# A change to a kernel

A Trainium2 kernel in raw Bass. Each change is traced through the code before it is run; then its result is given, and at the end why.

## The inputs

From the reference program:

~~~python
kernel_name = 'mk_adj_ffn_d1_adj_512_3ea8b1'
~~~

The reference program's inputs, by name, type and shape:

~~~text
x: float32 [128, 64, 512]
adj: float32 [64, 64]
L0_gnn_w_qkv: float32 [512, 1536]
L0_gnn_w_proj: float32 [512, 512]
L0_gnn_b_proj: float32 [512]
L0_gnn_ln_gamma: float32 [512]
L0_gnn_ln_beta: float32 [512]
L0_ffn_gfc1_w: float32 [512, 512]
L0_ffn_gfc1_b: float32 [512]
L0_ffn_gfc2_w: float32 [8, 512]
L0_ffn_gfc2_b: float32 [8]
L0_ffn_W1: float32 [2048, 512]
L0_ffn_b1: float32 [2048]
L0_ffn_W2: float32 [512, 2048]
L0_ffn_b2: float32 [512]
L0_ffn_ln_g: float32 [512]
L0_ffn_ln_b: float32 [512]
L0_ffn_tv_W1: float32 [8, 2048, 512]
L0_ffn_tv_b1: float32 [8, 2048]
L0_ffn_tv_W2: float32 [8, 512, 2048]
L0_ffn_tv_b2: float32 [8, 512]
L0_ffn_tv_ln_g: float32 [8, 512]
L0_ffn_tv_ln_b: float32 [8, 512]
~~~

## The kernel

This version passes the check below. Parts that the changes do not touch are left out, as marked.

~~~python
from contextlib import ExitStack
import concourse.bass as bass
import numpy as np
from concourse import mybir
P = 128
GRAPHS, NODES, D = 128, 64, 512
F, E, H = 2048, 8, 8
HD = D // H
TOK = GRAPHS * NODES
KD = D // P
EPS = 1e-5
LN_MERGE = 0.03
# ... lines 13 to 21 left out
GB = 32
GROUPS = GRAPHS // GB
GT = GB * NODES
PR = GT // P
FT = F // P
# ... lines 27 to 33 left out
def wait_apart(eng, sem, value, met, met_value):
    if not isinstance(value, int):
        value = eng.to_reg(value)
        eng.wait_ge(met, met_value)
    eng.wait_ge(sem, value)
# ... lines 39 to 47 left out
class Step:
    def __init__(self, j, par):
        self.j, self.par = j, par
        self.n = 2 * j + par
    def __add__(self, k):
        q = self.par + k
        return Step(self.j + q // 2, q % 2)
    def exists(self):
        return not isinstance(self.n, int) or self.n >= 0
ST = 256
NST = TOK // ST
TI = ST // P
# ... lines 60 to 62 left out
def attend(nc, t, keep):
    gate_sum = keep["gate_sum"]
    ident = keep["ident"]
    with ExitStack() as ctx:
        def sb(name, shape, dt=F32):
            return ctx.enter_context(nc.sbuf_tensor(name, shape, dt))
        def sem(name):
            return ctx.enter_context(nc.semaphore(name))
# ... lines 71 to 74 left out
        bproj = sb("bproj", [P, D])
        gamma = sb("gamma", [P, D])
        beta = sb("beta", [P, D])
# ... lines 78 to 80 left out
        x_in = sb("x_in", [P, 2, TI, D])
        x_res = sb("x_res", [P, TI, D])
# ... lines 83 to 93 left out
        o2 = sb("o2", [P, TI, D])
        ln = sb("ln", [P, TI, D])
        x1 = sb("x1", [P, TI, D])
        n2 = sb("n2", [P, TI, D])
        n2T = sb("n2T", [P, KD, ST])
# ... lines 99 to 102 left out
        st_x, ag_x, rs_x = sb("st_x", [P, TI, 6]), sb("ag_x", [P, TI, 2]), sb("rs_x", [P, TI])
        ve_x = sb("ve_x", [P, TI])
        st_y, ag_y, rs_y = sb("st_y", [P, 2 * TI, 6]), sb("ag_y", [P, 2 * TI, 2]), sb("rs_y", [P, 2 * TI])
        ve_y = sb("ve_y", [P, 2 * TI])
        ps_x = ctx.enter_context(nc.psum_tensor("ps_x", [P, 4, 512], F32))
# ... lines 108 to 113 stand in the diff
        x_emptied = sem("x_emptied")
        y_emptied_act, y_emptied_dve = sem("y_emptied_act"), sem("y_emptied_dve")
        z_emptied = sem("z_emptied")
        gate_summed = sem("gate_summed")
        n1_ready, var_x, rstd_x = sem("n1_ready"), sem("var_x"), sem("rstd_x")
        shifted, exp_done, inv_ready, probs_ready = sem("shifted"), sem("exp_done"), sem("inv_ready"), sem("probs_ready")
        var_y, rstd_y = sem("var_y"), sem("rstd_y")
        x1_ready, n2_ready = sem("x1_ready"), sem("n2_ready")
        x1_stored, n2_stored, n2T_stored = sem("x1_stored"), sem("n2_stored"), sem("n2T_stored")
# ... lines 123 to 135 left out
        XU, YU, ZU = 8, 10, 4
        Y_ORDER = ["S0", "S1", "P0a", "P0b", "O0", "P1a", "P1b", "R0", "O1", "R1"]
        Y_DVE = [u[0] in "SR" for u in Y_ORDER]
        NDVE = sum(Y_DVE)
        def yi(name):
            return Y_ORDER.index(name)
        def y_free(pe, s, k, needed=None):
            if needed is not None:
# ... lines 144 to 146 left out
                pe.wait_ge(y_emptied_act, s.n * (YU - NDVE) + rank)
# ... lines 148 to 154 left out
            if Y_DVE[prev]:
                wait_apart(pe, y_emptied_dve, ps.n * NDVE + rank, consts_in, 16 * NCONST)
            else:
                wait_apart(pe, y_emptied_act, ps.n * (YU - NDVE) + rank, consts_in, 16 * NCONST)
        def bank_y(k):
            return ps_y[:, k % 2, :]
        def act_rank(name):
            return sum(1 for i in range(yi(name) + 1) if not Y_DVE[i])
        def dve_rank(name):
            return sum(1 for i in range(yi(name) + 1) if Y_DVE[i])
        xt = t["x"].rearrange("(s i p) d -> s p i d", i=TI, p=P)
        x1t = t["x1"].rearrange("(s i p) d -> s p i d", i=TI, p=P)
        n2t = t["n2"].rearrange("(s i p) d -> s p i d", i=TI, p=P)
        n2Tt = t["n2T"].rearrange("k p (s c) -> s p k c", c=ST)
        def tile_of(dram, s):
            return dram[bass.ds(s.n, 1)].rearrange("s p i d -> (s p) i d")
        def run(engine, body, before, after):
            before()
            body(Step(0, 0), True, True)
            body(Step(0, 1), True, True)
            with engine.Fori(1, NST // 2 - 1) as j:
                body(Step(j, 0), True, True)
                body(Step(j, 1), True, True)
            body(Step(NST // 2 - 1, 0), True, False)
            body(Step(NST // 2 - 1, 1), False, False)
            after()
        NCONST = 9
        with nc.Block() as block:
            @block.sync
            def _(sp):
                def load_x(s):
                    q = s + (-2)
                    if q.exists():
                        sp.wait_ge(n1_ready, q.n + 1)
                    sp.dma_start(x_in[:, s.par], tile_of(xt, s)).then_inc(x_loaded[s.par], 16)
                def load_whole(s, m):
                    for src, at, n in ((t[f"tvW{m + 1}"], 0, CUT_E), (t[f"W{m + 1}"], CUT_E, CUT_B)):
                        src = src.rearrange("(s p c) -> s p c", p=P, c=n)
                        sp.dma_start(whole[:, m, at:at + n], src[bass.ds(s.n, 1)].rearrange("s p c -> (s p) c")
                                     ).then_inc(whole_in[m], 16)
                def store_parts(s, m):
                    wait_apart(sp, low_cut[m], s.n + 1, zero_set, 1)
                    for c in range(PAIRS):
                        sp.dma_start(rows_e[m][bass.ds(c * E * BLOCKS_E + s.n, 1)].rearrange("a h p c -> (a h) p c"),
                                     part[T_PART[c]][:, m, 0:CUT_E]).then_inc(parts_stored[m], 16)
                    for k in range(3):
# ... lines 201 to 206 stand in the diff
                        sp.dma_start(dst[:], t[src].rearrange("(k p) n -> p k n", p=P)).then_inc(consts_in, 16)
                    sp.dma_start(gfc1_b[:], t["gfc1_b"]).then_inc(consts_in, 16)
                    for dst, src in ((bproj, "bproj"), (gamma, "gamma"), (beta, "beta")):
                        sp.dma_start(dst[:], t[src].partition_broadcast(P)).then_inc(consts_in, 16)
                    for h in range(2):
                        sp.dma_start(adj[64 * h:64 * h + 64, :], t["adj"]).then_inc(consts_in, 16)
                    load_x(Step(0, 1))
                    for m in range(2):
                        load_whole(Step(0, 0), m)
                    sp.wait_ge(zero_set, 1)
                    for m in (1, 2):
                        for row in range(KROWS):
                            if row % HALF >= BASE_ROW + 3:
                                dst = t[f"s{m}"][row * HROW:(row + 1) * HROW].rearrange("(p a c) -> p a c", p=P, c=512)
                                sp.dma_start(dst, zero[:].unsqueeze(1).broadcast_to([P, dst.shape[1], 512])
                                             ).then_inc(zero_stored, 16)
# ... lines 223 to 247 stand in the diff
                    sp.wait_ge(zero_stored, 16 * 2 * 2 * (HALF - BASE_ROW - 3))
                    for m in range(2):
                        sp.wait_ge(parts_stored[m], STORES * NST)
                run(sp, body, before, after)
            @block.tensor
            def _(pe):
                def x_fill(s, k):
# ... lines 255 to 257 left out
                    elif q.exists():
# ... lines 259 to 277 left out
                def y_fill(s, name):
# ... lines 279 to 294 left out
                    elif name[0] == "P":
                        odd = int(name[2] == "b")
                        pe.wait_ge(probs_ready, 2 * s.n + odd + 1)
# ... lines 298 to 310 left out
                    last.then_inc(y_filled, 1)
                def z_fill(s, k):
                    if not s.exists():
                        return
                    q, prev = (s, k - 2) if k >= 2 else (s + (-1), k + 2)
                    if k == 2:
                        pe.wait_ge(z_emptied, ZU * s.n + 2)
                    elif q.exists():
                        pe.wait_ge(z_emptied, ZU * q.n + prev + 1)
                    bank = ps_z[:, k % 2, :]
                    if k < 2:
                        pe.wait_ge(n2_ready, TI * s.n + k + 1)
                        for c in range(KD):
                            last = pe.transpose(bank[:, c * P:(c + 1) * P], n2[:, k, c * P:(c + 1) * P], ident[:])
                    else:
                        for m in range(2):
                            ch = 2 * (k - 2) + m
                            for c in range(KD):
                                last = pe.matmul(bank[:, m * ST:(m + 1) * ST], gfc1[:, c, ch * P:(ch + 1) * P],
                                                 n2T[:, c, :], start=(c == 0), stop=(c == KD - 1))
                    last.then_inc(z_filled, 1)
                def before():
                    pe.wait_ge(consts_in, 16 * NCONST)
                    for k in range(XU):
                        x_fill(Step(0, 0), k)
                def body(s, has_x, has_l):
                    z = s + (-1)
                    def x(k):
                        if has_x:
# ... lines 340 to 365 stand in the diff
                run(pe, body, before, after)
            @block.scalar
            def _(act):
                def x_empty(s, k):
                    act.wait_ge(x_filled, XU * s.n + k + 1)
                    bank = ps_x[:, k % 4, :]
                    if k < 2:
                        dst = n1T[:, :, k * P:(k + 1) * P]
                        src = bank.rearrange("p (c n) -> p c n", n=P)
                    elif k < 6:
                        dst = qkT[:, s.par, 2 * (k - 2):2 * (k - 2) + 2, :]
                        src = bank.rearrange("p (c n) -> p c n", n=ST)
                    else:
                        dst, src = v[:, s.par, k - 6, :], bank
                    nc.scalar.activation(dst, src, ACT.Copy).then_inc(x_emptied, 1)
                def y_empty(s, name):
                    k, i = yi(name), int(name[1])
                    act.wait_ge(y_filled, YU * s.n + k + 1)
                    src = bank_y(k).rearrange("p (c n) -> p c n", n=P)
# ... lines 385 to 389 left out
                    nc.scalar.activation(dst, src, ACT.Copy).then_inc(y_emptied_act, 1)
                def exponent(s, i):
                    act.wait_ge(shifted, TI * s.n + i + 1)
                    nc.scalar.activation(scores[:, i], scores[:, i], ACT.Exp).then_inc(exp_done, 1)
                def z_empty(s, k):
                    if not s.exists():
                        return
                    q = s + (-1)
                    act.wait_ge(z_filled, ZU * s.n + k + 1)
                    bank = ps_z[:, k % 2, :]
                    if k < 2:
                        if k == 0 and q.exists():
                            act.wait_ge(n2T_stored, 16 * (q.n + 1))
                        nc.scalar.activation(n2T[:, :, k * P:(k + 1) * P], bank.rearrange("p (c n) -> p c n", n=P),
                                             ACT.Copy).then_inc(z_emptied, 1)
                        return
                    if q.exists():
                        act.wait_ge(gate_summed, 2 * q.n + k - 1)
                    for m in range(2):
                        ch = 2 * (k - 2) + m
                        last = nc.scalar.activation(gate_h[:, k - 2, m, :], bank[:, m * ST:(m + 1) * ST], ACT.Relu,
                                                    bias=gfc1_b[:, ch:ch + 1])
                    last.then_inc(z_emptied, 1)
                def cut_high(s, m):
                    act.wait_ge(whole_in[m], 32 * (s.n + 1))
                    q = s + (-1)
                    if q.exists():
                        act.wait_ge(parts_stored[m], STORES * (q.n + 1))
                    nc.scalar.activation(part[0][:, m, :], whole[:, m, :], ACT.Copy).then_inc(high_cut[m], 1)
                def cut_mid(s, m):
                    act.wait_ge(high_off[m], s.n + 1)
                    nc.scalar.activation(part[1][:, m, :], whole[:, m, :], ACT.Copy).then_inc(mid_cut[m], 1)
                def before():
                    act.wait_ge(consts_in, 16 * NCONST)
                    for k in range(XU):
                        x_empty(Step(0, 0), k)
                def body(s, has_x, has_l):
                    z = s + (-1)
# ... lines 428 to 435 stand in the diff
                    exponent(s, 0)
# ... lines 437 to 464 stand in the diff
                        count[0] += 1
                        ins.then_inc(dve_link, 1)
                        if by_stats:
                            wait_apart(dve, dve_link, base + count[0], consts_in, 16 * NCONST)
                        else:
                            dve.wait_ge(dve_link, base + count[0])
                    return link, count
                def normalise(s, base):
                    link, count = linker(base)
                    q = s + (-1)
                    dve.wait_ge(x_loaded[s.par], 16 * (s.j + 1))
                    for i in range(TI):
                        last = nc.vector.bn_stats(st_x[:, i, :], x_in[:, s.par, i, :])
                    link(last, True)
# ... lines 479 to 483 left out
                    nc.vector.tensor_scalar(ve_x[:], ag_x[:, :, 1], EPS, None, ALU.add).then_inc(var_x, 1)
# ... lines 485 to 492 left out
                def softmax_shift(s, i, link):
                    q = s + (-1)
                    dve.wait_ge(y_filled, YU * s.n + yi(f"S{i}") + 1)
                    if q.exists():
                        dve.wait_ge(probs_ready, 2 * q.n + i + 1)
                    nc.vector.scalar_tensor_tensor(
                        out=scores[:, i], in0=bank_y(yi(f"S{i}")).rearrange("p (h m) -> p h m", h=H),
                        scalar=float(HD) ** -0.5, in1=mask[:].unsqueeze(1).broadcast_to([P, H, NODES]),
                        op0=ALU.mult, op1=ALU.add).then_inc(y_emptied_dve, 1)
                    dve.wait_ge(y_emptied_dve, NDVE * s.n + dve_rank(f"S{i}"))
# ... lines 503 to 506 left out
                def softmax_total(s, i, link):
                    dve.wait_ge(exp_done, TI * s.n + i + 1)
                    link(nc.vector.tensor_reduce(total[:, i, :], scores[:, i], AX.X, ALU.add))
                    nc.vector.reciprocal(inv[:, i, :], total[:, i, :]).then_inc(inv_ready, 1)
                def gate_total(s, k):
                    if not s.exists():
                        return
                    dve.wait_ge(z_emptied, ZU * s.n + k + 1)
                    nc.vector.tensor_reduce(
                        gate_sum[:, 2 * (k - 2):2 * (k - 2) + 2, bass.ds(4 * s.n, 4)],
                        gate_h[:, k - 2].rearrange("p m (b n) -> p m b n", n=NODES), AX.X,
                        ALU.add).then_inc(gate_summed, 1)
                def norm(s, i, which, src, link):
                    c = 2 * i + which
                    q = s + (-1)
                    link(nc.vector.bn_stats(st_y[:, c, :], src), True)
                    link(nc.vector.bn_aggr(ag_y[:, c, :], st_y[:, c, :]))
                    if q.exists():
                        dve.wait_ge(rstd_y, 4 * q.n + c + 1)
# ... lines 526 to 547 stand in the diff
                    nc.vector.tensor_scalar(n2[:, i, :], x1[:, i, :], mean, rstd, ALU.subtract,
                                            ALU.mult).then_inc(n2_ready, 1)
                def take_high(s, m):
# ... lines 551 to 553 left out
                def cut_low(s, m):
                    dve.wait_ge(mid_cut[m], s.n + 1)
                    nc.vector.tensor_tensor(part[2][:, m, :], whole[:, m, :], part[1][:, m, :],
                                            ALU.subtract).then_inc(low_cut[m], 1)
                def before():
# ... lines 559 to 561 left out
                    dve.wait_ge(consts_in, 16 * NCONST)
                    nc.vector.tensor_scalar(mask[:], adj[:], 0.0, NEG, ALU.is_equal, ALU.mult).then_inc(consts_set, 1)
                    dve.wait_ge(consts_set, 3)
# ... lines 565 to 592 stand in the diff
            def _(pool):
                def power_x(s):
                    pool.wait_ge(var_x, s.n + 1)
                    if (s + (-1)).exists():
                        pool.wait_ge(n1_ready, s.n)
                    nc.gpsimd.tensor_tensor(rs_x[:], ve_x[:], power[:], ALU.pow).then_inc(rstd_x, 1)
                def scale(s, i):
                    q = s + (-1)
                    pool.wait_ge(inv_ready, TI * s.n + i + 1)
                    if q.exists():
                        pool.wait_ge(y_filled, YU * q.n + yi("P1" + "ab"[i]) + 1)
                    for g in range(2):
                        r = slice(g * NODES, (g + 1) * NODES)
                        for tile in range(TI):
# ... lines 607 to 609 left out
                                inv[r, i, hs].unsqueeze(2).broadcast_to([NODES, H // 2, NODES]), ALU.mult)
                    last.then_inc(probs_ready, 1)
                def power_y(s, c):
# ... lines 613 to 630 stand in the diff
            return ctx.enter_context(nc.sbuf_tensor(name, shape, dt))
        def sem(name):
            return ctx.enter_context(nc.semaphore(name))
# ... lines 634 to 642 left out
        lnp = sb("lnp", [E, 2, D])
# ... lines 644 to 650 left out
        with nc.Block() as block:
            @block.sync
            def _(sp):
                def load(dst, src):
                    sp.dma_start(dst, src).then_inc(loaded, 16)
                    nload[0] += 1
                sp.wait_ge(cleared, 3)
# ... lines 658 to 674 left out
            def _(dve):
# ... lines 676 to 679 left out
                count = [0]
                def link(ins):
                    count[0] += 1
                    ins.then_inc(cut, 1)
                    dve.wait_ge(cut, count[0])
# ... lines 685 to 714 left out
            def _(pe):
# ... lines 716 to 730 left out
def feed(nc, t, keep):
    gblk, g9, b1m, lnw, ident = keep["gblk"], keep["g9"], keep["b1m"], keep["lnw"], keep["ident"]
    tvb2 = keep["tvb2"]
    with ExitStack() as ctx:
        def sb(name, shape, dt=F32):
            return ctx.enter_context(nc.sbuf_tensor(name, shape, dt))
        def sem(name):
            return ctx.enter_context(nc.semaphore(name))
# ... lines 739 to 741 left out
        acc = sb("acc", [P, PR, D])
        pieces = sb("pieces", [KROWS, 4, PIECE], BF16)
        hid = sb("hid", [P, PR, P])
        hT = sb("hT", [P, GT])
# ... lines 746 to 753 stand in the diff
        ps_m = ctx.enter_context(nc.psum_tensor("ps_m", [P, 2, 1024], F32))
        ps_w = ctx.enter_context(nc.psum_tensor("ps_w", [P, 4, 512], F32))
        nT_loaded = sem("nT_loaded")
# ... lines 757 to 759 left out
        work = sem("work")
        work_act, work_dve = sem("work_act"), sem("work_dve")
        g_ready, b_ready, gtok_ready = sem("g_ready"), sem("b_ready"), sem("gtok_ready")
# ... lines 763 to 769 stand in the diff
        FIRST = ["La0", "La1", "Lb0", "T0", "T1", "Lb1", "T2", "T3"]
        INIT, NL1, NL2 = PR, len(FIRST), 16
        PER_T = NL1 + NL2
        PER_G = INIT + FT * PER_T
        DVE_G = INIT + FT * NL2
        CREDIT = 4
        UNITS = 4 * FT
        KEPT = 1
        def first_index(g, f, k):
            start = 0 if isinstance(f, int) and f == 0 else INIT + f * PER_T
            return g * PER_G + start + k + 1
        def second_index(g, f, k):
            return g * PER_G + INIT + f * PER_T + NL1 + k + 1
        def init_index(g, i):
            return g * PER_G + NL1 + i + 1
        def all_groups(engine, group):
            group(0, True, False)
            with engine.Fori(1, GROUPS - 1) as g:
                group(g, False, False)
            group(GROUPS - 1, False, True)
# ... lines 790 to 798 stand in the diff
                def unit(u, src, at):
                    for k in range(4):
                        sp.wait_ge(merged, 8 * u + 2 * k + 2)
                        sp.dma_start(pieces[:, k, :], src[bass.ds(at + k, 1)].rearrange("a p c -> (a p) c")
                                     ).then_inc(piece_in[k], 16)
                with sp.Fori(0, GROUPS) as g:
                    with sp.Fori(0, FT) as f:
# ... lines 806 to 811 left out
            def _(pe):
# ... lines 813 to 831 left out
                def free_first(g, f, k):
                    before = dve_base(g, f) - (INIT if isinstance(f, int) and f == 0 else 0)
                    pe.wait_ge(work_dve, before - 4 + k + 1)
# ... lines 835 to 853 left out
                def second_graphs(g, f, cd, q):
                    k = 8 * cd + q
                    if k >= 4:
                        pe.wait_ge(work_dve, dve_base(g, f) + k - 4 + 1)
                    elif isinstance(f, int) and f == 0:
                        pe.wait_ge(work_dve, dve_base(g, f) - 4 + k + 1)
# ... lines 860 to 867 left out
                def second_bias(g):
                    for i in range(INIT):
                        if i < 4:
                            pe.wait_ge(work_act, act_base(g, 0) + 4 + i + 1)
                        else:
                            pe.wait_ge(work_dve, CREDIT + g * DVE_G + i - 4 + 1)
                        pe.wait_ge(gtok_ready, g * INIT + i + 1)
                        pe.matmul(ps_w[:, i % 4, :], gtok[:, i % 2, :], tvb2[:], start=True, stop=True
                                  ).then_inc(work, 1)
# ... lines 877 to 913 left out
                def group(g, first, last):
                    wait_apart(pe, nT_loaded, 16 * (g + 1), power_set, 1)
# ... lines 916 to 924 left out
            def keep(eng, copy, u, second, s, q, done):
                eng.wait_ge(merged, 8 + 8 * u + q + 1)
                bank = ps_m[:, q % 2, :]
                if second:
                    src = bank.rearrange("p (r h b) -> p b h r", r=16, h=2)
                    dst = slot[:, s, :].rearrange("p (b h r) -> p b h r", b=GB, h=2)[:, :, :, 16 * q:16 * q + 16]
                    last = copy(dst, src)
                else:
                    for m in range(2):
                        c = 2 * (q % 2) + m
                        src = bank[:, 512 * m:512 * (m + 1)].rearrange("p (r h b) -> p b h r", r=8, h=2)
# ... lines 936 to 940 left out
            def _(act):
# ... lines 942 to 964 left out
                def gates_of(g, is_first):
                    if not is_first:
                        act.wait_ge(merged, 8 + 8 * UNITS * g)
                    nc.scalar.activation(gnow[:].rearrange("p (h b) -> p h b", b=GB).unsqueeze(1),
                                         gblk[0:KROWS, bass.ds(g, 1)], ACT.Copy).then_inc(g_ready, 1)
# ... lines 970 to 1005 left out
                def group(g, first, last):
# ... lines 1007 to 1010 left out
                    if last:
                        act.wait_ge(shift_ready, GROUPS)
# ... lines 1013 to 1019 left out
            def _(dve):
                LINKS = 2 + PR
                def copy(dst, src):
                    return nc.vector.tensor_copy(dst, src)
                def keep_dve(u, second, s, q):
                    keep(dve, copy, u, second, s, q, kept_dve)
                def add_second(g, f, cd, q):
                    k = 8 * cd + q
                    if q % 4 == 0:
                        dve.wait_ge(work_dve, CREDIT + g * DVE_G + INIT + f * NL2 + k - 4)
                    dve.wait_ge(work, second_index(g, f, k))
# ... lines 1031 to 1037 stand in the diff
                        for h in range(2):
                            last = nc.vector.tensor_copy(
                                gtok[:, i % 2, h * NODES:(h + 1) * NODES],
                                g9[:, bass.ds(g * GB + 2 * i + h, 1)].broadcast_to([E + 1, NODES]))
                        last.then_inc(gtok_ready, 1)
# ... lines 1043 to 1053 stand in the diff
                def link(ins, g, k, by_stats=False):
                    ins.then_inc(link_f, 1)
                    if by_stats:
                        wait_apart(dve, link_f, g * LINKS + k, power_set, 1)
                    else:
                        dve.wait_ge(link_f, g * LINKS + k)
                def stats(g):
                    dve.wait_ge(work_dve, CREDIT + (g + 1) * DVE_G)
                    for i in range(PR):
                        ins = nc.vector.bn_stats(st[:, i, :], acc[:, i, :])
                    link(ins, g, 1, True)
                    for i in range(PR):
                        ins = nc.vector.bn_aggr(ag[:, i, :], st[:, i, :])
                    link(ins, g, 2)
                    nc.vector.tensor_scalar(ve[:], ag[:, :, 1], EPS, None, ALU.add).then_inc(var_f, 1)
# ... lines 1069 to 1071 left out
                def scale_rows(g, rows):
                    for i in rows:
                        dve.wait_ge(normed, g * PR + i + 1)
                        link(nc.vector.tensor_tensor(acc[:, i, :], acc[:, i, :], lnw[:, 0, :], ALU.mult),
                             g, 3 + i)
                        nc.vector.tensor_tensor(acc[:, i, :], acc[:, i, :], lnw[:, 1, :], ALU.add).then_inc(scaled, 1)
                def tile(g, f, following, unfinished=False):
                    u = g * UNITS + f * 4
                    if unfinished:
                        stats(g - 1)
                    for q in (1, 3, 5, 7):
                        keep_dve(u + 1, False, 1, q)
                        if unfinished:
                            scale_rows(g - 1, range(q - 1, q + 1))
                    for q in (1, 3, 5, 7):
                        keep_dve(u + 2, True, 0, q)
# ... lines 1088 to 1094 stand in the diff
                        add_second(g, f, 0, q)
                    for q in range(8):
                        if q % 2 and following:
                            keep_dve(u + 4, False, 0, q)
                        add_second(g, f, 1, q)
                def group(g, first, last):
                    tile(g, 0, 1, not first)
# ... lines 1102 to 1104 left out
                    if last:
                        stats(g)
                        scale_rows(g, range(PR))
                nc.vector.memset(power[:], -0.5).then_inc(power_set, 1)
                dve.sem_inc(work_dve, CREDIT)
                dve.sem_inc(kept_dve, KEPT)
                for q in (1, 3, 5, 7):
                    keep_dve(0, False, 0, q)
                all_groups(dve, group)
            @block.gpsimd
# ... lines 1115 to 1158 stand in the diff
            return ctx.enter_context(nc.sbuf_tensor(name, shape, dt))
        keep = {
            "ident": sb("ident", [P, P]),
            "gate_sum": sb("gate_sum", [P, KD, GRAPHS]),
            "gblk": sb("gblk", [P, GROUPS, 2, GB], BF16),
            "g9": sb("g9", [E + 1, GRAPHS]),
            "b1m": sb("b1m", [P, FT, GRAPHS]),
            "lnw": sb("lnw", [P, 2, D]),
            "tvb2": sb("tvb2", [E + 1, D]),
        }
        ident_in = ctx.enter_context(nc.semaphore("ident_in"))
        with nc.Block() as block:
            @block.sync
            def _(sp):
                sp.dma_start(keep["ident"][:], t["ident"]).then_inc(ident_in, 16)
                sp.wait_ge(ident_in, 16)
# ... lines 1175 to 1232 left out
~~~

## The check

Each version is built for the chip and then run in the instruction-level simulator with its race detector on. The run must end, and the outputs must be finite and agree with the reference within bounds. A version can fail by a data race, a semaphore race, a deadlock, NaN or inf, wrong values, a read of memory that it has not written, or a refusal by the build. The simulator fills memory that was never written with NaN and refuses most reads of bytes that still belong to an earlier tile.

## Change 1, to the kernel above

~~~diff
--- before.py
+++ after.py
@@ -108,6 +108,7 @@
         ps_y = ctx.enter_context(nc.psum_tensor("ps_y", [P, 2, 512], F32))
         ps_z = ctx.enter_context(nc.psum_tensor("ps_z", [P, 2, 512], F32))
         consts_in, consts_set = sem("consts_in"), sem("consts_set")
+        rest_added = sem("rest_added")
         x_loaded = [sem("x_loaded0"), sem("x_loaded1")]
         res_loaded = sem("res_loaded")
         x_filled, y_filled, z_filled = sem("x_filled"), sem("y_filled"), sem("z_filled")
@@ -201,6 +202,16 @@
                         sp.dma_start(rows_b[m][bass.ds((BASE_ROW + k) * BLOCKS_B + s.n, 1)
                                                ].rearrange("a h p c -> (a h) p c"),
                                      part[k][:, m, CUT_E:CUT]).then_inc(parts_stored[m], 16)
+                def store_n2T(s):
+                    sp.wait_ge(z_emptied, ZU * s.n + 2)
+                    sp.dma_start(n2Tt[bass.ds(s.n, 1)].rearrange("s p k c -> (s p) k c"),
+                                 n2T[:]).then_inc(n2T_stored, 16)
+                def store_x1(s):
+                    sp.wait_ge(x1_ready, TI * (s.n + 1))
+                    sp.dma_start(tile_of(x1t, s), x1[:]).then_inc(x1_stored, 16)
+                def store_n2(s):
+                    sp.wait_ge(n2_ready, TI * (s.n + 1))
+                    sp.dma_start(tile_of(n2t, s), n2[:]).then_inc(n2_stored, 16)
                 def before():
                     load_x(Step(0, 0))
                     for dst, src in ((wqkv, "wqkv"), (gfc1, "gfc1T"), (wproj, "wproj")):
@@ -223,25 +234,27 @@
                 def body(s, has_x, has_l):
                     if has_l:
                         load_x(s + 2)
+                    r = s + (-2)
+                    if r.exists():
+                        store_n2T(r)
+                    store_parts(s, 0)
+                    if has_x:
+                        load_whole(s + 1, 0)
                     q = s + (-1)
                     if q.exists():
-                        sp.wait_ge(x1_ready, TI * (q.n + 1))
+                        store_x1(q)
                     sp.dma_start(x_res[:], tile_of(xt, s)).then_inc(res_loaded, 16)
                     if q.exists():
-                        sp.wait_ge(z_emptied, 4 * q.n + 2)
-                        sp.dma_start(n2Tt[bass.ds(q.n, 1)].rearrange("s p k c -> (s p) k c"),
-                                     n2T[:]).then_inc(n2T_stored, 16)
-                    for m in range(2):
-                        store_parts(s, m)
-                        if has_x:
-                            load_whole(s + 1, m)
-                    sp.wait_ge(x1_ready, TI * (s.n + 1))
-                    sp.dma_start(tile_of(x1t, s), x1[:]).then_inc(x1_stored, 16)
-                    sp.wait_ge(n2_ready, TI * (s.n + 1))
-                    sp.dma_start(tile_of(n2t, s), n2[:]).then_inc(n2_stored, 16)
+                        store_n2(q)
+                    store_parts(s, 1)
+                    if has_x:
+                        load_whole(s + 1, 1)
                 def after():
-                    sp.wait_ge(z_emptied, 4 * (NST - 1) + 2)
-                    sp.dma_start(n2Tt[NST - 1], n2T[:]).then_inc(n2T_stored, 16)
+                    end = Step(NST // 2 - 1, 1)
+                    store_n2T(end + (-1))
+                    store_x1(end)
+                    store_n2(end)
+                    store_n2T(end)
                     sp.wait_ge(n2T_stored, 16 * NST)
                     sp.wait_ge(x1_stored, 16 * NST)
                     sp.wait_ge(n2_stored, 16 * NST)
@@ -340,26 +353,26 @@
                             x_fill(s + 1, k)
                     y_fill(s, "S0")
                     y_fill(s, "S1")
-                    z_fill(z, 0)
-                    z_fill(z, 1)
                     x(0)
                     x(1)
                     x(2)
                     x(3)
                     y_fill(s, "P0a")
                     y_fill(s, "P0b")
-                    z_fill(z, 2)
                     y_fill(s, "O0")
                     x(4)
                     y_fill(s, "P1a")
                     y_fill(s, "P1b")
-                    z_fill(z, 3)
                     y_fill(s, "R0")
                     y_fill(s, "O1")
                     x(5)
                     y_fill(s, "R1")
+                    z_fill(z, 0)
+                    z_fill(z, 1)
                     x(6)
+                    z_fill(z, 2)
                     x(7)
+                    z_fill(z, 3)
                 def after():
                     for k in range(ZU):
                         z_fill(Step(NST // 2 - 1, 1), k)
@@ -428,8 +441,6 @@
                     def x(k):
                         if has_x:
                             x_empty(s + 1, k)
-                    z_empty(z, 0)
-                    z_empty(z, 1)
                     x(0)
                     x(1)
                     cut_high(s, 0)
@@ -437,28 +448,30 @@
                     exponent(s, 1)
                     x(2)
                     x(3)
-                    cut_high(s, 1)
+                    cut_mid(s, 0)
                     y_empty(s, "P0a")
                     y_empty(s, "P0b")
-                    z_empty(z, 2)
                     y_empty(s, "O0")
+                    cut_high(s, 1)
                     x(4)
-                    cut_mid(s, 0)
                     y_empty(s, "P1a")
                     y_empty(s, "P1b")
-                    z_empty(z, 3)
                     y_empty(s, "O1")
                     x(5)
                     cut_mid(s, 1)
+                    z_empty(z, 0)
+                    z_empty(z, 1)
                     x(6)
+                    z_empty(z, 2)
                     x(7)
+                    z_empty(z, 3)
                 def after():
                     for k in range(ZU):
                         z_empty(Step(NST // 2 - 1, 1), k)
                 run(act, body, before, after)
             @block.vector
             def _(dve):
-                L_LINKS, Y_LINKS = 2, TI * (2 + 8)
+                L_LINKS, Y_LINKS, W_LINKS = 2, TI * 2, TI * 6
                 def linker(base):
                     count = [0]
                     def link(ins, by_stats=False):
@@ -526,22 +539,21 @@
                     nc.vector.tensor_scalar(ve_y[:, c:c + 1], ag_y[:, c, 1:2], EPS, None, ALU.add).then_inc(var_y, 1)
                     dve.wait_ge(rstd_y, 4 * s.n + c + 1)
                     return ag_y[:, c, 0:1], rs_y[:, c:c + 1]
+                def empty_projection(s, i):
+                    dve.wait_ge(y_filled, YU * s.n + yi(f"R{i}") + 1)
+                    nc.vector.tensor_tensor(o2[:, i, :], bank_y(yi(f"R{i}")), bproj[:],
+                                            ALU.add).then_inc(y_emptied_dve, 1)
                 def finish(s, i, link):
                     q = s + (-1)
-                    dve.wait_ge(y_filled, YU * s.n + yi(f"R{i}") + 1)
-                    first = nc.vector.tensor_tensor(o2[:, i, :], bank_y(yi(f"R{i}")), bproj[:], ALU.add)
-                    first.then_inc(y_emptied_dve, 1)
                     dve.wait_ge(y_emptied_dve, NDVE * s.n + dve_rank(f"R{i}"))
                     mean, rstd = norm(s, i, 0, o2[:, i, :], link)
                     link(nc.vector.tensor_scalar(ln[:, i, :], o2[:, i, :], mean, rstd, ALU.subtract, ALU.mult))
                     link(nc.vector.tensor_tensor(ln[:, i, :], ln[:, i, :], gamma[:], ALU.mult))
-                    link(nc.vector.tensor_tensor(ln[:, i, :], ln[:, i, :], beta[:], ALU.add))
-                    link(nc.vector.tensor_tensor(ln[:, i, :], ln[:, i, :], o2[:, i, :], ALU.add))
-                    dve.wait_ge(res_loaded, 16 * (s.n + 1))
                     if q.exists():
                         dve.wait_ge(x1_stored, 16 * (q.n + 1))
                         dve.wait_ge(n2_stored, 16 * (q.n + 1))
                         dve.wait_ge(z_filled, ZU * q.n + 2)
+                    dve.wait_ge(rest_added, 2 * TI * s.n + 2 * i + 2)
                     nc.vector.tensor_tensor(x1[:, i, :], x_res[:, i, :], ln[:, i, :], ALU.add).then_inc(x1_ready, 1)
                     dve.wait_ge(x1_ready, TI * s.n + i + 1)
                     mean, rstd = norm(s, i, 1, x1[:, i, :], link)
@@ -565,28 +577,41 @@
                     normalise(Step(0, 0), 0)
                     normalise(Step(0, 1), L_LINKS)
                 def body(s, has_x, has_l):
-                    base = (L_LINKS + Y_LINKS) * s.n + 2 * L_LINKS
+                    base = (L_LINKS + Y_LINKS + W_LINKS) * s.n + 2 * L_LINKS
+                    z, y = s + (-1), s + (-2)
+                    if z.exists():
+                        base -= W_LINKS
                     if not has_x:
                         base -= L_LINKS
-                    z = s + (-1)
                     link, count = linker(base)
                     for i in range(TI):
                         softmax_shift(s, i, link)
                     take_high(s, 0)
                     for i in range(TI):
                         softmax_total(s, i, link)
+                    gate_total(y, 2)
+                    gate_total(y, 3)
+                    if z.exists():
+                        finish(z, 0, link)
+                    cut_low(s, 0)
+                    empty_projection(s, 0)
                     take_high(s, 1)
-                    gate_total(z, 2)
-                    gate_total(z, 3)
-                    for i in range(TI):
-                        cut_low(s, i)
-                        finish(s, i, link)
-                    assert count[0] == Y_LINKS
+                    if z.exists():
+                        finish(z, 1, link)
+                    empty_projection(s, 1)
+                    cut_low(s, 1)
+                    assert count[0] == Y_LINKS + (W_LINKS if z.exists() else 0)
                     if has_l:
                         normalise(s + 2, base + count[0])
                 def after():
-                    gate_total(Step(NST // 2 - 1, 1), 2)
-                    gate_total(Step(NST // 2 - 1, 1), 3)
+                    end = Step(NST // 2 - 1, 1)
+                    link, _ = linker((L_LINKS + Y_LINKS + W_LINKS) * NST - W_LINKS)
+                    gate_total(end + (-1), 2)
+                    gate_total(end + (-1), 3)
+                    for i in range(TI):
+                        finish(end, i, link)
+                    gate_total(end, 2)
+                    gate_total(end, 3)
                     dve.wait_ge(gate_summed, 2 * NST)
                 run(dve, body, before, after)
             @block.gpsimd
@@ -613,18 +638,31 @@
                     pool.wait_ge(var_y, 4 * s.n + c + 1)
                     nc.gpsimd.tensor_tensor(rs_y[:, c:c + 1], ve_y[:, c:c + 1], power[:, 0:1],
                                             ALU.pow).then_inc(rstd_y, 1)
+                def add_rest(s, i):
+                    if i == 0:
+                        pool.wait_ge(res_loaded, 16 * (s.n + 1))
+                    nc.gpsimd.tensor_tensor(x_res[:, i, :], x_res[:, i, :], beta[:], ALU.add).then_inc(rest_added, 1)
+                    pool.wait_ge(rest_added, 2 * TI * s.n + 2 * i + 1)
+                    pool.wait_ge(y_emptied_dve, NDVE * s.n + dve_rank(f"R{i}"))
+                    nc.gpsimd.tensor_tensor(x_res[:, i, :], x_res[:, i, :], o2[:, i, :], ALU.add).then_inc(rest_added, 1)
                 def before():
                     pool.wait_ge(consts_set, 3)
                     power_x(Step(0, 0))
                     power_x(Step(0, 1))
+                def finish(s):
+                    for i in range(TI):
+                        power_y(s, 2 * i)
+                        add_rest(s, i)
+                        power_y(s, 2 * i + 1)
                 def body(s, has_x, has_l):
                     scale(s, 0)
                     scale(s, 1)
-                    for c in range(4):
-                        power_y(s, c)
+                    pool.wait_ge(probs_ready, 2 * s.n + 2)
+                    if (s + (-1)).exists():
+                        finish(s + (-1))
                     if has_l:
                         power_x(s + 2)
-                run(pool, body, before, lambda: None)
+                run(pool, body, before, lambda: finish(Step(NST // 2 - 1, 1)))
 def gates(nc, t, keep):
     with ExitStack() as ctx:
         def sb(name, shape, dt=F32):
@@ -746,8 +784,7 @@
         gnow = sb("gnow", [KROWS, 2 * GB], BF16)
         bnow = sb("bnow", [P, GB])
         gtok = sb("gtok", [E + 1, 2, P])
-        x_row = sb("x_row", [P, 2, D])
-        n_row = sb("n_row", [P, 2, D])
+        x_row = sb("x_row", [P, 2, 2, D])
         st, ag = sb("st_f", [P, PR, 6]), sb("ag_f", [P, PR, 2])
         ve, rs, shift = sb("ve_f", [P, PR]), sb("rs_f", [P, PR]), sb("shift_f", [P, PR])
         power = sb("power_f", [P, PR])
@@ -763,7 +800,7 @@
         power_set = sem("power_set")
         var_f, rstd_f = sem("var_f"), sem("rstd_f")
         x_in = [sem("x_in0"), sem("x_in1")]
-        n_in = [sem("n_in0"), sem("n_in1")]
+        acc_in = sem("acc_in")
         y_out = [sem("y_out0"), sem("y_out1")]
         shift_ready, normed, scaled, y_ready = sem("shift_ready"), sem("normed"), sem("scaled"), sem("y_ready")
         link_f = sem("link_f")
@@ -790,9 +827,9 @@
         s1 = t["s1"].rearrange("(p v c) -> v p c", p=KROWS, c=PIECE)
         s2 = t["s2"].rearrange("(p v c) -> v p c", p=KROWS, c=PIECE)
         nTt = t["n2T"].rearrange("k p (g c) -> g p k c", c=GT)
-        n2t = t["n2"].rearrange("(i p) d -> i p d", p=P)
-        x1t = t["x1"].rearrange("(i p) d -> i p d", p=P)
-        yt = t["y"].rearrange("(i p) d -> i p d", p=P)
+        n2t = t["n2"].rearrange("(a i p) d -> a p i d", i=4, p=P)
+        x1t = t["x1"].rearrange("(a i p) d -> a p i d", i=2, p=P)
+        yt = t["y"].rearrange("(a i p) d -> a p i d", i=2, p=P)
         with nc.Block() as block:
             @block.sync
             def _(sp):
@@ -1031,7 +1068,7 @@
                     part = acc[:, 2 * q:2 * q + 2, 256 * cd:256 * cd + 256]
                     nc.vector.tensor_tensor(part, ps_w[:, k % 4, :].rearrange("p (i d) -> p i d", d=256),
                                             part, ALU.add).then_inc(work_dve, 1)
-                def second_bias(g, is_first):
+                def second_bias(g):
                     def spread(i):
                         if i >= 2:
                             dve.wait_ge(work, init_index(g, i - 2))
@@ -1043,11 +1080,9 @@
                     spread(0)
                     spread(1)
                     for i in range(INIT):
-                        dve.wait_ge(n_in[i % 2], 16 * (g * (INIT // 2) + i // 2 + 1))
-                        if not is_first:
-                            dve.wait_ge(y_ready, (g - 1) * PR + i + 1)
+                        dve.wait_ge(acc_in, 16 * (g * (INIT // 4) + i // 4 + 1))
                         dve.wait_ge(work, init_index(g, i))
-                        nc.vector.tensor_tensor(acc[:, i, :], ps_w[:, i % 4, :], n_row[:, i % 2, :],
+                        nc.vector.tensor_tensor(acc[:, i, :], ps_w[:, i % 4, :], acc[:, i, :],
                                                 ALU.add).then_inc(work_dve, 1)
                         if i + 2 < INIT:
                             spread(i + 2)
@@ -1088,7 +1123,7 @@
                         if unfinished:
                             scale_rows(g - 1, range(8 + q - 1, 8 + q + 1))
                     if isinstance(f, int) and f == 0:
-                        second_bias(g, not unfinished)
+                        second_bias(g)
                     for q in range(8):
                         if q % 2:
                             keep_dve(u + 3, True, 1, q)
@@ -1115,44 +1150,45 @@
             def _(pool):
                 def load_nT(g):
                     pool.dma_start(nT[:], nTt[bass.ds(g, 1)].rearrange("g p k c -> (g p) k c")).then_inc(nT_loaded, 16)
-                def load_row(g, i, rows, src, landed):
-                    pool.dma_start(rows[:, i % 2, :], src[bass.ds(g * PR + i, 1)].rearrange("a p d -> (a p) d")
-                                   ).then_inc(landed[i % 2], 16)
+                def load_acc(g, a):
+                    pool.dma_start(acc[:, 4 * a:4 * a + 4, :],
+                                   n2t[bass.ds(g * (PR // 4) + a, 1)].rearrange("a p i d -> (a p) i d")
+                                   ).then_inc(acc_in, 16)
+                PAIR = PR // 2
+                def load_x(g, i):
+                    pool.dma_start(x_row[:, i % 2], x1t[bass.ds(g * PAIR + i, 1)].rearrange("a p i d -> (a p) i d")
+                                   ).then_inc(x_in[i % 2], 16)
                 def group(g, first, last):
-                    for i in range(INIT - 2):
-                        wait_apart(pool, work_dve, CREDIT + g * DVE_G + i + 1, power_set, 1)
-                        load_row(g, i + 2, n_row, n2t, n_in)
                     for i in range(2):
                         if not first:
-                            wait_apart(pool, y_out[i], 16 * g * (PR // 2), power_set, 1)
-                        load_row(g, i, x_row, x1t, x_in)
+                            wait_apart(pool, y_out[i], 16 * g * (PAIR // 2), power_set, 1)
+                        load_x(g, i)
                     if not last:
                         wait_apart(pool, work, first_index(g, FT - 1, FIRST.index("Lb1")), power_set, 1)
                         load_nT(g + 1)
-                        wait_apart(pool, work_dve, CREDIT + g * DVE_G + INIT, power_set, 1)
-                        for i in range(2):
-                            load_row(g + 1, i, n_row, n2t, n_in)
                     pool.wait_ge(var_f, g + 1)
                     nc.gpsimd.tensor_tensor(rs[:], ve[:], power[:], ALU.pow).then_inc(rstd_f, 1)
-                    for i in range(PR):
+                    for i in range(PAIR):
                         b = i % 2
-                        pool.wait_ge(x_in[b], 16 * (g * (PR // 2) + i // 2 + 1))
-                        pool.wait_ge(scaled, g * PR + i + 1)
-                        nc.gpsimd.tensor_tensor(x_row[:, b, :], acc[:, i, :], x_row[:, b, :],
+                        pool.wait_ge(x_in[b], 16 * (g * (PAIR // 2) + i // 2 + 1))
+                        pool.wait_ge(scaled, g * PR + 2 * i + 2)
+                        nc.gpsimd.tensor_tensor(x_row[:, b], acc[:, 2 * i:2 * i + 2, :], x_row[:, b],
                                                 ALU.add).then_inc(y_ready, 1)
-                        wait_apart(pool, y_ready, g * PR + i + 1, power_set, 1)
-                        pool.dma_start(yt[bass.ds(g * PR + i, 1)].rearrange("a p d -> (a p) d"),
-                                       x_row[:, b, :]).then_inc(y_out[b], 16)
-                        if 1 <= i < PR - 1:
-                            wait_apart(pool, y_out[1 - b], 16 * (g * (PR // 2) + (i - 1) // 2 + 1), power_set, 1)
-                            load_row(g, i + 1, x_row, x1t, x_in)
+                        wait_apart(pool, y_ready, g * PAIR + i + 1, power_set, 1)
+                        if i % 2 and not last:
+                            load_acc(g + 1, i // 2)
+                        pool.dma_start(yt[bass.ds(g * PAIR + i, 1)].rearrange("a p i d -> (a p) i d"),
+                                       x_row[:, b]).then_inc(y_out[b], 16)
+                        if 1 <= i < PAIR - 1:
+                            wait_apart(pool, y_out[1 - b], 16 * (g * (PAIR // 2) + (i - 1) // 2 + 1), power_set, 1)
+                            load_x(g, i + 1)
                 pool.wait_ge(power_set, 1)
                 load_nT(0)
-                for i in range(2):
-                    load_row(0, i, n_row, n2t, n_in)
+                for a in range(PR // 4):
+                    load_acc(0, a)
                 all_groups(pool, group)
                 for b in range(2):
-                    pool.wait_ge(y_out[b], 16 * GROUPS * PR // 2)
+                    pool.wait_ge(y_out[b], 16 * GROUPS * PAIR // 2)
 def graph_ffn(nc, t):
     with ExitStack() as ctx:
         def sb(name, shape, dt=F32):
~~~

### Trace

1. The hunks, in order.
- attend semaphores: `rest_added` is new.
- SP helpers `store_n2T`, `store_x1`, `store_n2`; SP body/after reordered (`x_res`, `x1`, `n2`, `n2T`, `parts_stored`, `whole_in`).
- PE body: the `z_fill(z, k)` calls move to the end (`ps_z`). ACT body: `z_empty` moves likewise, and the cuts are reordered.
- DVE: `Y_LINKS` is split with `W_LINKS`; `empty_projection` is split out of `finish`; beta and o2 are no longer added there; `finish` is delayed one step and `gate_total` two.
- Pool: `add_rest` in place on `x_res`, with `finish(s-1)`.
- feed: `x_row` doubles and `n_row` goes. `n_in[2]` becomes the single `acc_in`; the DRAM views take 4 or 2 rows; DVE `second_bias` adds onto `acc`; Pool has `load_acc` and `load_x` in pairs.

2. Link counts. Each `finish` has two `norm` calls of 2 links plus 2 on `ln`, so 6, and TI*6 = 12 = `W_LINKS`. The softmax part had 2 per tile in the old constant, and has 4 in total now. `before` leaves 4. Body 0 has base 4 and makes 4+2. Body 1 has base 18+4-12 = 10 = 4+6. A middle body adds 18. The last body subtracts 2 because body NST-2 has no normalise. After all bodies the total is 4+18*NST-12-4 = 18*NST-12, which `linker((L_LINKS + Y_LINKS + W_LINKS) * NST - W_LINKS)` matches.

3. Is `o2` overwritten while Pool still reads it? `empty_projection(s, 0)` follows `finish(z, 0)`, which waits `rest_added >= 4z+2`, Pool's second add of tile 0. `empty_projection(s, 1)` follows the wait for 4z+4. Both overwrites come after Pool's read.

4. `x_res`: SP loads step s after `store_x1(q)` waits `x1_ready >= 2s`. The x1 op of tile 1 follows `rest_added = 4(s-1)+4`, so Pool's in-place adds and DVE's reads are over. Pool waits `res_loaded >= 16*(s.n+1)` first. Between its two adds it waits 4s+2i+1. `beta` is covered through `consts_set >= 3`, which DVE reaches after `consts_in`. The sum x + beta + o2 + ln*gamma is the old one, regrouped.

5. Do the delayed stores and DVE wait on each other? In body s, `finish(z, 0)` wants `x1_stored` and `n2_stored` at 16(s-1). SP issues those for s-2 in body s-1. It wants `z_filled >= 4(s-2)+2`, filled by PE at the end of body s-1. SP in body s first waits `z_emptied >= 4(s-2)+2` (ACT, body s-1), then `low_cut[0] >= s+1`. DVE gives that after `finish(z, 0)`, which needs nothing later from SP. Pool order is power_y 0, add_rest 0, power_y 1, then 2, add_rest 1, 3, the order of DVE's needs.

6. Could DVE block on `R0`? `empty_projection(s, 0)` wants PE's `R0`, index 7, whose bank predecessor `P1a` is emptied by ACT after `cut_high(s, 1)` and `x(4)`. `cut_high(s, 1)` needs `parts_stored[1]` of s-1, stored at the end of SP body s-1. `cut_mid(s, 0)` needs `take_high(s, 0)`, placed early on DVE. `R1` needs only `R0` emptied on DVE and `O1` emptied on ACT. PE reaches `z_fill(z, 0)` after `R1`, so its wait on `n2_ready` holds up nothing `finish(z, 1)` needs. No cycle appears on the printed lines.

7. `n2T`: ACT `z_empty(z, 0)` in body s waits `n2T_stored >= 16(s-1)`. SP issues that store (of s-2) near the start of body s. PE's matmul reads of s-2 ended before ACT's `z_empty(s-2, 3)`. `gate_h`: `z_empty(z, 2)` wants `gate_summed >= 2(s-2)+1`, from `gate_total(y, 2)` in the same body. In `after`, SP stores end-1, then x1, n2, then n2T of end, while DVE does `gate_total(end-1)`, both finishes, then `gate_total(end)`. Each wait has its increment.

8. feed, `x_row`: 2*2*512*4 = 8 KiB replaces two of 4 KiB, so space is equal. PR = 16, PAIR = 8. Pair i+1 reuses slot 1-b, last held by pair i-1, whose output count is 16*(4g+(i-1)//2+1), the value waited. `scaled >= 16g+2i+2` covers both rows. At group start `y_out[i] >= 64g` holds the slot. The x indices 8g+i and n2 indices 4g+a fit the views, and shapes [P,4,512] and [P,2,512] match.

9. `load_acc(g+1, i//2)` at i = 1, 3, 5, 7 overwrites rows 0-3, 4-7, 8-11, 12-15 after `y_ready >= 8g+i+1`, so Pool has read them. DVE's last `scale_rows` comes before its `second_bias`, so Pool can reach i = 7 before DVE blocks. The removed `y_ready` wait would be carried by `acc_in`, if that wait identifies its DMA.

10. Does it? The prologue issues `load_acc(0, 0)` to `load_acc(0, 3)` back to back, each `.then_inc(acc_in, 16)`, with no wait between. DVE then does `dve.wait_ge(acc_in, 16 * (g * (INIT // 4) + i // 4 + 1))`: 16 for rows 0-3, 32 for rows 4-7, 48, 64. Only 64 names all four. The Trainium skill's page "DMA: Bandwidth & Descriptors" states that each of up to 16 engines posts its own +1, and that with two DMAs in flight on one semaphore a partial threshold can pass before the earlier DMA has landed. Nor does one queue order completion.

11. Could something else close it? At g = 0 DVE also waits `work`, an increment by PE, which says nothing of these loads; likely elapsed time is no ordering. In later groups the loads at i = 1, 3, 5, 7 have waits on `x_in`, `scaled`, `y_ready` and `y_out` between them; the four prologue loads have no wait between them. The old pair `n_in[i % 2]` had one load open per semaphore, since each refill followed `work_dve` of the row that had waited for the previous one.

12. Other shared DMA semaphores: `x1_stored`, `n2_stored`, `n2T_stored` and `res_loaded` each have a consumer wait between successive DMAs, through `finish` or `z_empty`. `x_in[b]` and `y_out[b]` have one open transfer each. Only `acc_in` is exposed.

13. Weighing: the attend rearrangement traces clean. The first fault expected is the `acc_in` wait at 16 in `second_bias(0)`, with four unordered DMAs adding to it: a semaphore race, present on every run as an ordering gap, whether or not stale bytes are read. The doubt is whether the detector treats loads of one Pool queue as completing in order.

Verdict before the run: it fails with a semaphore race (chance of passing: 30 in 100).

### Result

The version failed with a semaphore race.

~~~text
SemaphoreRace: DVE (I-14128) waits for semaphore $168 acc_in >= 16, which can be met by Pool (I-16182) (incremented it to 16) and also by Pool (I-16185) (incremented it to 64): on hardware the wait may pass after either.
~~~

## Trying a fix

Step 10 found this: DVE's I-14128 is the `acc_in` wait for 16; Pool's I-16182 and I-16185, reaching 16 and 64, are the first and last prologue `load_acc`. Each quarter of `acc` gets its own semaphore, without serialising the loads.

~~~diff
--- before.py
+++ after.py
@@ -801,5 +801,5 @@
         var_f, rstd_f = sem("var_f"), sem("rstd_f")
         x_in = [sem("x_in0"), sem("x_in1")]
-        acc_in = sem("acc_in")
+        acc_in = [sem(f"acc_in{a}") for a in range(PR // 4)]
         y_out = [sem("y_out0"), sem("y_out1")]
         shift_ready, normed, scaled, y_ready = sem("shift_ready"), sem("normed"), sem("scaled"), sem("y_ready")
@@ -1081,5 +1081,5 @@
                     spread(1)
                     for i in range(INIT):
-                        dve.wait_ge(acc_in, 16 * (g * (INIT // 4) + i // 4 + 1))
+                        dve.wait_ge(acc_in[i // 4], 16 * (g + 1))
                         dve.wait_ge(work, init_index(g, i))
                         nc.vector.tensor_tensor(acc[:, i, :], ps_w[:, i % 4, :], acc[:, i, :],
@@ -1154,5 +1154,5 @@
                     pool.dma_start(acc[:, 4 * a:4 * a + 4, :],
                                    n2t[bass.ds(g * (PR // 4) + a, 1)].rearrange("a p i d -> (a p) i d")
-                                   ).then_inc(acc_in, 16)
+                                   ).then_inc(acc_in[a], 16)
                 PAIR = PR // 2
                 def load_x(g, i):
~~~

Each semaphore now receives one load per group, so 16 * (g + 1) names exactly that load. The load for g + 1 follows `y_ready` and `scaled`; DVE raises `scaled` after its wait for g, so the load's increment is ordered after that wait. Three semaphores are added, two more than the passing version held net of `n_in`; the total is likely within the 256 on the core, of which some are reserved. A second race in the rearranged attend phase or the paired rows could still be hidden, but none is visible. Chance of passing: 84 in 100.

The patched version passed the check.

The run confirms that the race on `acc_in` is gone and that no other fault showed in the check; the patched version was not run on a chip. The patch cures the fault. It adds no wait: the four loads of the first group can still be in flight together, and the paired rows and the rearranged attend phase stay. It costs three more semaphores than change 1, and the printed code shows no second place to mend.

## Why change 1 failed

The rule comes from the Trainium skill's page "DMA: Bandwidth & Descriptors": DMAs in flight on one semaphore can fill a partial threshold together. Before the change, `n_in[i % 2]` had one load open per semaphore.

A chip would be exposed too: the wait can pass before block 0 has landed, so the add may read stale `acc`, or a late write may replace its sum.

The trace in hindsight. The forecast before the run was right, and step 10 decided it. The result also settles step 13's doubt about whether the detector treats loads of one Pool queue as completing in order: for these four loads, counted on one semaphore with no wait between them, it does not.

Step 5 is false in "SP in body s first waits `z_emptied`": while `has_l` holds, `load_x(s + 2)` first waits `n1_ready >= s+1`. DVE meets that in body s-2, or in `before` for the first two steps, so no cycle follows.

Step 6's "`R1` needs only `R0` emptied" rested on the left-out lines of `y_fill` and on the `needed` branch of `y_free`. The patched version, which keeps that order, ran to its end.

To carry over. When per-slot DMA semaphores are merged into one counter, check whether several of its DMAs can be open at once; if so, only the full total identifies data, and DMAs that can be open together but are waited for separately need separate semaphores, or an order that puts the issue of the later one after the completion of the earlier one, such as a wait for it.
